# Masked cross-attention with residual, then a top-2 mixture-of-experts layer

A Trainium2 kernel in raw Bass, and a series of changes to it. Each change is traced through the code, then its result is given.

A sweep of 75 ticks runs 64 tiles of 128 tokens through normalisation, masked attention, a residual add and router logits, with each engine working on a tile at a different stage. Every four tiles, the router's two choices become row numbers, and the gpsimd queue scatters the finished rows of `xe` into `x1_rows`, grouped by first expert. Rows behind each expert's last token, and 128 rows at `NOWHERE`, are filled from `pad`, whose `SKIP` indices make later scatters drop them. Two passes of 71 blocks then load 128 rows each, apply one expert, and scatter to `z_rows` and finally to `out`. Explicit semaphores order all engines and transfers, and `bi`, `bo` and the later buffers reuse the memory of the sweep's buffers.

## The inputs

The reference program's inputs, by name, type and shape:

~~~text
x: float32 [64, 128, 512]
ctx_2048: float32 [64, 128, 512]
mask_BxS2_bk0: bool [64, 128]
L0_ffn_G: float32 [512, 8]
L0_ffn_gate_w: float32 [8, 64, 512]
L0_ffn_up_w: float32 [8, 64, 512]
L0_ffn_down_w: float32 [8, 512, 64]
L0_ffn_lora_A: float32 [8, 16, 512]
L0_ffn_lora_B: float32 [8, 512, 16]
~~~

## The kernel

This version passes the check below.

~~~python
from contextlib import ExitStack
import numpy as np
import concourse.bass as bass
from concourse import mybir
F32 = mybir.dt.float32
BF16 = mybir.dt.bfloat16
I32 = mybir.dt.int32
U32 = mybir.dt.uint32
U8 = mybir.dt.uint8
ALU = mybir.AluOpType
ACT = mybir.ActivationFunctionType
AX = mybir.AxisListType
B, S, D = 64, 128, 512
P = 128
KD = D // P
E, FE, R = 8, 64, 16
TOK = B * S
EPS = 1e-5
BIG = 1e30
SCALE = 1.0 / np.sqrt(float(D))
TB = 4
NB = B // TB
REGION = TOK + 2 * P
NOWHERE = E // 2 * REGION
ROWS = NOWHERE + P
SKIP = 1 << 20
XW, MEAN, RSTD, W1, ROW1, W2, ROW2, TOKEN = 520, 512, 513, 514, 515, 516, 517, 518
ZW, H_AT, META = 1028, D, 2 * D
NMETA = 4
NQ = TOK // P + E - 1
GU = 2 * FE + R
KG = FE + R
WE = KD * GU + D
SWEEP = B + 11
TICKS = 2 * (NQ + 2)
RX, RC, RE = 11, 5, 16
RI, RO = 8, 8
IDENT, BEFORE, BASE, SIGN, BLOCK0, STEP, IOTA, UPTO, PART, IDS = 0, 128, 256, 264, 272, 280, 288, 296, 360, 361
NCONST = IDS + TB
def xattn_moe(nc, x, cc, mask, wd, g, consts, out):
    with ExitStack() as stack:
        def sb_of(held, name, shape, dt=F32):
            return held.enter_context(nc.sbuf_tensor(name, [P] + shape, dt))
        def sb(name, shape, dt=F32):
            return sb_of(stack, name, shape, dt)
        def sem(name):
            return stack.enter_context(nc.semaphore(name))
        def bank(name):
            return stack.enter_context(nc.psum_tensor(name, [P, 512], F32))
        banks = [bank(f"bank{i}") for i in range(8)]
        xT_ps, sc_ps, pT_ps, h2T_ps = banks[0], banks[1], banks[2], banks[5]
        rd_ps, rt_ps = banks[3:5], banks[6:8]
        hT_ps, gu_ps, gT_ps, y_ps = banks[0:2], banks[2:4], banks[4], banks[5:7]
        wd_sb = sb("wd_sb", [E, WE])
        wd_flat = wd_sb[:].rearrange("p e f -> p (e f)")
        g_sb = sb("g_sb", [KD, E])
        const_sb = sb("const_sb", [NCONST])
        ident = const_sb[:, IDENT:IDENT + P]
        before, ones, tile_of = sb("before", [P], BF16), sb("ones", [P], BF16), sb("tile_of", [B], BF16)
        nhalf, nhalf4 = sb("nhalf", [1]), sb("nhalf4", [TB])
        pad, zeros = sb("pad", [ZW]), sb("zeros", [S])
        t1 = sb("t1", [2, KG])
        counts, blocks = sb("counts", [2, E], I32), sb("blocks", [2, E], I32)
        ends2, ends, past = sb("ends2", [2, E, E]), sb("ends", [2, E]), sb("past", [2, E])
        begins, first_row = sb("begins", [2, E]), sb("first_row", [2, E + 1])
        jump, jumps = sb("jump", [2, E]), sb("jumps", [2])
        expert, table = sb("expert", [2]), sb("table", [4])
        table_i, fill_i = sb("table_i", [4, P], I32), sb("fill_i", [2 * E], I32)
        with ExitStack() as sweep:
            x_sb = sb_of(sweep, "x_sb", [RX, D])
            cc_sb = sb_of(sweep, "cc_sb", [RC, 2, D])
            mask_sb, any_sb = sb_of(sweep, "mask_sb", [S], U8), sb_of(sweep, "any_sb", [1])
            bias, valid = sb_of(sweep, "bias", [S], BF16), sb_of(sweep, "valid", [B])
            st1, mv1, var1, rstd1 = sb_of(sweep, "st1", [2, 6]), sb_of(sweep, "mv1", [2, TB, 2]), sb_of(sweep, "var1", [TB]), sb_of(sweep, "rstd1", [2, TB])
            neg1, shift1 = sb_of(sweep, "neg1", [TB]), sb_of(sweep, "shift1", [2, TB])
            xn, xnT = sb_of(sweep, "xn", [2, D]), sb_of(sweep, "xnT", [2, KD, P])
            masked, rowmin = sb_of(sweep, "masked", [2, S]), sb_of(sweep, "rowmin", [2, 1])
            prob, rowsum, rinv = sb_of(sweep, "prob", [2, S]), sb_of(sweep, "rowsum", [2, 1]), sb_of(sweep, "rinv", [2, 1])
            pT = sb_of(sweep, "pT", [2, S])
            xe = sb_of(sweep, "xe", [RE, XW])
            st2, var2, shift2 = sb_of(sweep, "st2", [2, 6]), sb_of(sweep, "var2", [2, 1]), sb_of(sweep, "shift2", [2, 1])
            h2, h2T = sb_of(sweep, "h2", [2, D]), sb_of(sweep, "h2T", [2, KD, P])
            top, which = sb_of(sweep, "top", [TB, E]), sb_of(sweep, "which", [TB, E], U32)
            lexp, lsum, linv = sb_of(sweep, "lexp", [TB, E]), sb_of(sweep, "lsum", [TB]), sb_of(sweep, "linv", [TB])
            hot = sb_of(sweep, "hot", [2, TB + 1, 2 * E], BF16)
            place = sb_of(sweep, "place", [TB, 2, E])
        bi, bo = sb("bi", [RI, ZW]), sb("bo", [RO, ZW])
        hT = sb("hT", [2, KD, P])
        th, gg, ggT = sb("th", [2, FE]), sb("gg", [2, KG]), sb("ggT", [2, P])
        x1_rows = nc.dram_tensor("x1_rows", (ROWS, XW), F32).ap()
        z_rows = nc.dram_tensor("z_rows", (ROWS, ZW), F32).ap()
        out_rows = out.rearrange("b s d -> (b s) d")
        x_loaded = [sem(f"x_loaded{i}") for i in range(RX)]
        cc_loaded = [sem(f"cc_loaded{i}") for i in range(RC)]
        const_loaded, g_loaded, wd_loaded = map(sem, ("const_loaded", "g_loaded", "wd_loaded"))
        mask_loaded = sem("mask_loaded")
        set_up, pad_set, before_ready = sem("set_up"), sem("pad_set"), sem("before_ready")
        st1_done, mv1_ready, rstd1_step, xn_ready = map(sem, ("st1_done", "mv1_ready", "rstd1_step", "xn_ready"))
        xT_done, xnT_ready, scores_done = map(sem, ("xT_done", "xnT_ready", "scores_done"))
        any_ready, valid_done, valid_ready, bias_ready = map(sem, ("any_ready", "valid_done", "valid_ready", "bias_ready"))
        masked_ready, prob_ready, rinv_ready = map(sem, ("masked_ready", "prob_ready", "rinv_ready"))
        pT_done, pT_ready, readout_done, x1_ready = map(sem, ("pT_done", "pT_ready", "readout_done", "x1_ready"))
        st2_done, mv2_ready, rstd2_step, h2_ready = map(sem, ("st2_done", "mv2_ready", "rstd2_step", "h2_ready"))
        h2T_done, h2T_ready, logits_done = map(sem, ("h2T_done", "h2T_ready", "logits_done"))
        top_ready, which_ready, gap_ready, lexp_ready, hot_ready = map(sem, ("top_ready", "which_ready", "gap_ready", "lexp_ready", "hot_ready"))
        lsum_ready, linv_ready, count_done, signed_ready, place_step, row_ready, seen_ready, token_ready = map(
            sem, ("lsum_ready", "linv_ready", "count_done", "signed_ready", "place_step", "row_ready", "seen_ready", "token_ready"))
        x1_scattered = [sem(f"x1_scattered{i}") for i in range(RE // TB)]
        total_done, tab_step, table_ready, tabT_done, tabT_ready, fill_ready = map(
            sem, ("total_done", "tab_step", "table_ready", "tabT_done", "tabT_ready", "fill_ready"))
        padded1, padded2 = sem("padded1"), sem("padded2")
        block_loaded = [sem(f"block_loaded{i}") for i in range(RI)]
        block_stored = [sem(f"block_stored{i}") for i in range(RO)]
        h_ready, hT_done, hT_ready, gu_done, th_ready, t1_ready, gg_ready, ggT_done, ggT_ready, y_done, meta_ready, z_ready = map(
            sem, ("h_ready", "hT_done", "hT_ready", "gu_done", "th_ready", "t1_ready", "gg_ready", "ggT_done", "ggT_ready",
                  "y_done", "meta_ready", "z_ready"))
        def stored_before(q, s):
            return 16 * len(range(s, q, RO))
        norm_groups = [(0, 1), (1, TB)] + [(n, n + TB) for n in range(TB, B, TB)]
        def norms_done(n):
            return 4 * next(i + 1 for i, (lo, hi) in enumerate(norm_groups) if n < hi)
        def in_sweep(t, stage):
            return 0 <= t - stage < B
        def in_tick(t, stage):
            k, q = divmod(t - stage, NQ + 2)
            return k * NQ + q if 0 <= k < 2 and q < NQ else None
        block = stack.enter_context(nc.Block())
        @block.sync
        def _(sp):
            def load_x(n):
                if n >= RX:
                    sp.wait_ge(x1_ready, n - RX + 1)
                sp.dma_start(x_sb[:, n % RX, :], x[n]).then_inc(x_loaded[n % RX], 16)
            def load_cc(n):
                if n >= RC:
                    sp.wait_ge(readout_done, n - RC + 1)
                sp.dma_start(cc_sb[:, n % RC, :, :], cc[n]).then_inc(cc_loaded[n % RC], 16)
            load_x(0)
            load_x(1)
            load_x(2)
            load_cc(0)
            load_x(3)
            load_x(4)
            load_cc(1)
            load_x(5)
            load_cc(2)
            load_x(6)
            load_cc(3)
            load_x(7)
            load_x(8)
            load_cc(4)
            load_x(9)
            load_x(10)
            for n in range(5, B):
                if n + 6 < B:
                    load_x(n + 6)
                load_cc(n)
                if n % 4 == 0 and n // 4 - 2 in range(E):
                    e = n // 4 - 2
                    sp.dma_start(wd_sb[:, e, :], wd[:, e, :]).then_inc(wd_loaded, 16)
            def pad_z():
                for e in range(E):
                    at = sp.value_load(fill_i[0:1, E + e:E + e + 1], min_val=0, max_val=NOWHERE - P)
                    sp.dma_start(z_rows[bass.ds(at, P), :], pad[:]).then_inc(padded2, 16)
                sp.dma_start(z_rows[NOWHERE:NOWHERE + P, :], pad[:]).then_inc(padded2, 16)
            def load_block(q, rows, width):
                k, at = divmod(q, NQ)
                first = sp.value_load(table_i[0:1, 2 + k, at:at + 1], min_val=0, max_val=NOWHERE)
                if q >= RI:
                    sp.wait_ge(z_ready, q - RI + 1)
                sp.dma_start(bi[:, q % RI, 0:width], rows[bass.ds(first, P), :]).then_inc(block_loaded[q % RI], 16)
            sp.wait_ge(tabT_ready, 1)
            for i in range(RE // TB):
                sp.wait_ge(x1_scattered[i], 16 * RE * (B // RE) // (RE // TB))
            sp.wait_ge(padded1, 16 * (E + 1))
            for q in range(NQ):
                load_block(q, x1_rows, XW)
                if q == RI:
                    pad_z()
            sp.wait_ge(padded2, 16 * (E + 1))
            for s in range(RO):
                sp.wait_ge(block_stored[s], stored_before(NQ, s))
            for q in range(NQ, 2 * NQ):
                load_block(q, z_rows, ZW)
            for s in range(RO):
                sp.wait_ge(block_stored[s], stored_before(2 * NQ, s))
        @block.tensor
        def _(pe):
            def turn_x(n):
                pe.wait_ge(xn_ready, n + 1)
                if n >= 1:
                    pe.wait_ge(xnT_ready, n)
                for k in range(KD):
                    mm = pe.transpose(xT_ps[:, k * P:(k + 1) * P], xn[:, n % 2, k * P:(k + 1) * P], ident)
                mm.then_inc(xT_done, 1)
            def scores(n):
                pe.wait_ge(xnT_ready, n + 1)
                pe.wait_ge(cc_loaded[n % RC], 16 * (n // RC + 1))
                if n >= 1:
                    pe.wait_ge(masked_ready, n)
                else:
                    pe.wait_ge(bias_ready, 1)
                    pe.wait_ge(before_ready, 1)
                pe.matmul(sc_ps[:, 0:S], tile_of[0:B, n:n + 1].broadcast_to([B, S]), bias[0:B, :], start=True, stop=False)
                for k in range(KD):
                    mm = pe.matmul(sc_ps[:, 0:S], xnT[:, n % 2, k, :], cc_sb[:, n % RC, 1, k * S:(k + 1) * S], start=False, stop=(k == KD - 1))
                mm.then_inc(scores_done, 1)
            def turn_prob(n):
                pe.wait_ge(prob_ready, n + 1)
                if n >= 1:
                    pe.wait_ge(pT_ready, n)
                pe.transpose(pT_ps[:, 0:S], prob[:, n % 2, :], ident).then_inc(pT_done, 1)
            def readout(n):
                pe.wait_ge(pT_ready, n + 1)
                if n >= 2:
                    pe.wait_ge(x1_ready, n - 1)
                pe.matmul(rd_ps[n % 2][:], pT[:, n % 2, :], cc_sb[:, n % RC, 0, :], start=True, stop=True).then_inc(readout_done, 1)
            def turn_h2(n):
                pe.wait_ge(h2_ready, n + 1)
                if n >= 1:
                    pe.wait_ge(h2T_ready, n)
                for k in range(KD):
                    mm = pe.transpose(h2T_ps[:, k * P:(k + 1) * P], h2[:, n % 2, k * P:(k + 1) * P], ident)
                mm.then_inc(h2T_done, 1)
            def logits(n):
                m, b = divmod(n, TB)
                pe.wait_ge(h2T_ready, n + 1)
                if n == 0:
                    pe.wait_ge(g_loaded, 16)
                    pe.wait_ge(valid_ready, 1)
                if b == 0 and m >= 2:
                    pe.wait_ge(signed_ready, m - 1)
                for k in range(KD):
                    mm = pe.matmul(rt_ps[m % 2][:, b * E:(b + 1) * E], h2T[:, n % 2, k, :], g_sb[:, k, :], start=(k == 0), stop=(k == KD - 1))
                mm.then_inc(logits_done, 1)
            def rank(m):
                i, width = m % 2, 2 * E
                counted = rt_ps[i][:, 64:64 + TB * width]
                pe.wait_ge(hot_ready, m + 1)
                pe.wait_ge(seen_ready, m + 1)
                if m == 0:
                    pe.wait_ge(before_ready, 2)
                chosen = hot[:, i, 0:TB, :].rearrange("p b f -> p (b f)")
                pe.matmul(counted, before[:], chosen, start=True, stop=False)
                for back in range(1, TB):
                    pe.matmul(counted[:, back * width:], ones[:], chosen[:, 0:(TB - back) * width], start=False, stop=False)
                pe.matmul(counted, ones[:], hot[:, i, TB:TB + 1, :].broadcast_to([P, TB, width]), start=False, stop=True).then_inc(count_done, 1)
            pe.wait_ge(const_loaded, 16)
            pe.wait_ge(any_ready, 1)
            pe.matmul(rt_ps[0][:, 0:B], any_sb[0:B, :].broadcast_to([B, P]), ident[0:B, 0:B], start=True, stop=True).then_inc(valid_done, 1)
            for t in range(SWEEP):
                if in_sweep(t, 1):
                    scores(t - 1)
                if in_sweep(t, 2):
                    turn_prob(t - 2)
                if in_sweep(t, 0):
                    turn_x(t)
                if in_sweep(t, 5):
                    logits(t - 5)
                if in_sweep(t, 10) and (t - 10) % TB == 0:
                    rank((t - 10) // TB)
                if in_sweep(t, 2):
                    readout(t - 2)
                if in_sweep(t, 4):
                    turn_h2(t - 4)
            pe.wait_ge(seen_ready, NB + 1)
            pe.matmul(rt_ps[NB % 2][:, 0:2 * E], ones[:], hot[:, NB % 2, TB, :], start=True, stop=True).then_inc(total_done, 1)
            pe.wait_ge(table_ready, 1)
            for k in range(4):
                mm = pe.matmul(rt_ps[1][0:1, k * P:(k + 1) * P], table[:, k:k + 1], ident, start=True, stop=True)
            mm.then_inc(tabT_done, 1)
            def turn_h(q):
                if q < NQ:
                    pe.wait_ge(h_ready, q + 1)
                    h = bo[:, q % RO, H_AT:H_AT + D]
                else:
                    pe.wait_ge(block_loaded[q % RI], 16 * (q // RI + 1))
                    h = bi[:, q % RI, H_AT:H_AT + D]
                if q >= 2:
                    pe.wait_ge(hT_ready, q - 1)
                for k in range(KD):
                    mm = pe.transpose(hT_ps[q % 2][:, k * P:(k + 1) * P], h[:, k * P:(k + 1) * P], ident)
                mm.then_inc(hT_done, 1)
            def expert_at(q):
                k, at = divmod(q, NQ)
                return pe.value_load(table_i[0:1, k, at:at + 1], min_val=0, max_val=(E - 1) * WE)
            def gate_up(q, at):
                pe.wait_ge(hT_ready, q + 1)
                if q >= 2:
                    pe.wait_ge(gg_ready, q - 1)
                for k in range(KD):
                    mm = pe.matmul(gu_ps[q % 2][:, 0:GU], hT[:, q % 2, k, :], wd_flat[:, bass.ds(at + k * GU, GU)], start=(k == 0), stop=(k == KD - 1))
                mm.then_inc(gu_done, 1)
            def turn_gated(q):
                pe.wait_ge(gg_ready, q + 1)
                if q >= 1:
                    pe.wait_ge(ggT_ready, q)
                pe.transpose(gT_ps[0:KG, 0:P], gg[:, q % 2, :], ident).then_inc(ggT_done, 1)
            def down(q, at):
                pe.wait_ge(ggT_ready, q + 1)
                if q >= 2:
                    pe.wait_ge(z_ready, q - 1)
                pe.matmul(y_ps[q % 2][:], ggT[0:KG, q % 2, :], wd_flat[0:KG, bass.ds(at + KD * GU, D)], start=True, stop=True).then_inc(y_done, 1)
            pe.wait_ge(tabT_ready, 1)
            pe.wait_ge(wd_loaded, 16 * E)
            experts = {}
            for t in range(TICKS):
                turn, into, back = in_tick(t, 0), in_tick(t, 1), in_tick(t, 2)
                if turn is not None:
                    experts[turn] = expert_at(turn)
                if turn is not None:
                    turn_h(turn)
                if back is not None:
                    turn_gated(back)
                if into is not None:
                    gate_up(into, experts[into])
                if back is not None:
                    down(back, experts.pop(back))
        @block.scalar
        def _(act):
            def keep_xT(n):
                act.wait_ge(xT_done, n + 1)
                if n >= 2:
                    act.wait_ge(scores_done, n - 1)
                act.copy(xnT[:, n % 2, :, :], xT_ps[:].rearrange("p (k s) -> p k s", k=KD)).then_inc(xnT_ready, 1)
            def keep_pT(n):
                act.wait_ge(pT_done, n + 1)
                if n >= 2:
                    act.wait_ge(readout_done, n - 1)
                act.activation(pT[:, n % 2, :], pT_ps[:, 0:S], ACT.Copy, scale=valid[:, n:n + 1]).then_inc(pT_ready, 1)
            def keep_h2T(n):
                act.wait_ge(h2T_done, n + 1)
                if n >= 2:
                    act.wait_ge(logits_done, n - 1)
                act.copy(h2T[:, n % 2, :, :], h2T_ps[:].rearrange("p (k s) -> p k s", k=KD)).then_inc(h2T_ready, 1)
            def normalise_x1(n):
                act.wait_ge(rstd2_step, 3 * n + 3)
                if n >= 2:
                    act.wait_ge(h2T_done, n - 1)
                act.activation(h2[:, n % 2, :], xe[:, n % RE, 0:D], ACT.Identity, scale=xe[:, n % RE, RSTD:RSTD + 1],
                               bias=shift2[:, n % 2, :]).then_inc(h2_ready, 1)
            def normalise_x(n):
                m, b = divmod(n, TB)
                act.wait_ge(rstd1_step, norms_done(n))
                if n >= 2:
                    act.wait_ge(xT_done, n - 1)
                act.activation(xn[:, n % 2, :], x_sb[:, n % RX, :], ACT.Identity, scale=rstd1[:, m % 2, b:b + 1],
                               bias=shift1[:, m % 2, b:b + 1]).then_inc(xn_ready, 1)
            def softmax_exp(n):
                act.wait_ge(masked_ready, n + 1)
                if n >= 2:
                    act.wait_ge(pT_done, n - 1)
                    act.wait_ge(rinv_ready, n - 1)
                act.activation(prob[:, n % 2, :], masked[:, n % 2, :], ACT.Exp, scale=-1.0, bias=rowmin[:, n % 2, :],
                               accum_out=rowsum[:, n % 2, :]).then_inc(prob_ready, 1)
            def router_exp(m):
                act.wait_ge(gap_ready, m + 1)
                act.activation(lexp[:], lexp[:], ACT.Exp).then_inc(lexp_ready, 1)
            act.dma_start(mask_sb[0:B, :], mask).then_inc(mask_loaded, 16)
            act.dma_start(const_sb[:], consts).then_inc(const_loaded, 16)
            act.dma_start(g_sb[:], g).then_inc(g_loaded, 16)
            act.wait_ge(const_loaded, 16)
            act.copy(tile_of[:], ident[:, 0:B]).then_inc(before_ready, 1)
            act.copy(before[:], const_sb[:, BEFORE:BEFORE + P]).then_inc(before_ready, 1)
            normalise_x(0)
            act.wait_ge(valid_done, 1)
            act.copy(valid[:], rt_ps[0][:, 0:B]).then_inc(valid_ready, 1)
            for t in range(SWEEP):
                if in_sweep(t, 2):
                    keep_pT(t - 2)
                if in_sweep(t, 1):
                    softmax_exp(t - 1)
                if in_sweep(t, 0):
                    keep_xT(t)
                if in_sweep(t, 9) and (t - 9) % TB == 0:
                    router_exp((t - 9) // TB)
                if in_sweep(t, 3):
                    normalise_x1(t - 3)
                if in_sweep(t, -1):
                    normalise_x(t + 1)
                if in_sweep(t, 4):
                    keep_h2T(t - 4)
            def pad_x1():
                act.wait_ge(pad_set, 2)
                act.wait_ge(fill_ready, 1)
                for e in range(E):
                    at = act.value_load(fill_i[0:1, e:e + 1], min_val=0, max_val=NOWHERE - P)
                    act.dma_start(x1_rows[bass.ds(at, P), :], pad[:, 0:XW]).then_inc(padded1, 16)
                act.dma_start(x1_rows[NOWHERE:NOWHERE + P, :], pad[:, 0:XW]).then_inc(padded1, 16)
            act.wait_ge(tabT_done, 1)
            act.copy(table_i[0:1, :, :], rt_ps[1][0:1, :].rearrange("p (k q) -> p k q", k=4)).then_inc(tabT_ready, 1)
            pad_x1()
            def keep_hT(q):
                act.wait_ge(hT_done, q + 1)
                if q >= 2:
                    act.wait_ge(gu_done, q - 1)
                act.copy(hT[:, q % 2, :, :], hT_ps[q % 2][:].rearrange("p (k s) -> p k s", k=KD)).then_inc(hT_ready, 1)
            def half_tanh(q):
                act.wait_ge(gu_done, q + 1)
                if q >= 2:
                    act.wait_ge(t1_ready, q - 1)
                act.activation(th[:, q % 2, :], gu_ps[q % 2][:, 0:FE], ACT.Tanh, scale=0.5).then_inc(th_ready, 1)
            def keep_gated(q):
                act.wait_ge(ggT_done, q + 1)
                if q >= 2:
                    act.wait_ge(y_done, q - 1)
                act.copy(ggT[0:KG, q % 2, :], gT_ps[0:KG, 0:P]).then_inc(ggT_ready, 1)
            for t in range(TICKS):
                turn, into, back = in_tick(t, 0), in_tick(t, 1), in_tick(t, 2)
                if turn is not None:
                    keep_hT(turn)
                if back is not None:
                    keep_gated(back)
                if into is not None:
                    half_tanh(into)
        @block.vector
        def _(dve):
            def stats_x(n):
                m, b = divmod(n, TB)
                dve.wait_ge(x_loaded[n % RX], 16 * (n // RX + 1))
                if n >= 2:
                    dve.wait_ge(mv1_ready, n - 1)
                dve.bn_stats(st1[:, n % 2, :], x_sb[:, n % RX, :]).then_inc(st1_done, 1)
                if m >= 2:
                    dve.wait_ge(rstd1_step, norms_done(n - 2 * TB))
                dve.wait_ge(st1_done, n + 1)
                dve.bn_aggr(mv1[:, m % 2, b, :], st1[:, n % 2, :]).then_inc(mv1_ready, 1)
            def mask_rows():
                dve.wait_ge(mask_loaded, 16)
                dve.tensor_reduce(any_sb[0:B, :], mask_sb[0:B, :], AX.X, ALU.max).then_inc(any_ready, 1)
                dve.wait_ge(any_ready, 1)
                dve.tensor_scalar(bias[0:B, :], mask_sb[0:B, :], any_sb[0:B, :], BIG, ALU.subtract, ALU.mult).then_inc(bias_ready, 1)
            def mask_scores(n):
                dve.wait_ge(scores_done, n + 1)
                if n >= 2:
                    dve.wait_ge(prob_ready, n - 1)
                dve.tensor_tensor_reduce(masked[:, n % 2, :], sc_ps[:, 0:S], zeros[:], -SCALE, 3e38, ALU.add, ALU.min,
                                         rowmin[:, n % 2, :]).then_inc(masked_ready, 1)
            def row_weights(n):
                dve.wait_ge(prob_ready, n + 1)
                if n >= 2:
                    dve.wait_ge(x1_ready, n - 1)
                dve.reciprocal(rinv[:, n % 2, :], rowsum[:, n % 2, :]).then_inc(rinv_ready, 1)
            def add_readout(n):
                m, b = divmod(n, TB)
                dve.wait_ge(rinv_ready, n + 1)
                dve.wait_ge(readout_done, n + 1)
                if n >= RE and b == 0:
                    slots = RE // TB
                    dve.wait_ge(x1_scattered[m % slots], 16 * TB * (m // slots))
                dve.scalar_tensor_tensor(out=xe[:, n % RE, 0:D], in0=rd_ps[n % 2][:], scalar=rinv[:, n % 2, :], in1=x_sb[:, n % RX, :],
                                         op0=ALU.mult, op1=ALU.add).then_inc(x1_ready, 1)
            def stats_x1(n):
                dve.wait_ge(x1_ready, n + 1)
                if n >= 2:
                    dve.wait_ge(mv2_ready, n - 1)
                dve.bn_stats(st2[:, n % 2, :], xe[:, n % RE, 0:D]).then_inc(st2_done, 1)
                dve.wait_ge(st2_done, n + 1)
                dve.bn_aggr(xe[:, n % RE, MEAN:RSTD + 1], st2[:, n % 2, :]).then_inc(mv2_ready, 1)
            def slots_of(m):
                at = TB * m % RE
                return slice(at, at + TB)
            def pick(m):
                ps = rt_ps[m % 2]
                dve.wait_ge(logits_done, TB * m + TB)
                if m >= 1:
                    dve.wait_ge(lexp_ready, m)
                for b in range(TB):
                    op = dve.max(top[:, b, :], ps[:, b * E:(b + 1) * E])
                op.then_inc(top_ready, 1)
                dve.wait_ge(top_ready, m + 1)
                if m >= 1:
                    dve.wait_ge(hot_ready, m)
                for b in range(TB):
                    op = dve.max_index(which[:, b, :], top[:, b, :], ps[:, b * E:(b + 1) * E])
                op.then_inc(which_ready, 1)
            def choose(m):
                dve.wait_ge(which_ready, m + 1)
                dve.tensor_tensor(hot[:, m % 2, 0:TB, :].rearrange("p b (k e) -> p b k e", k=2),
                                  which[:, :, 0:2].rearrange("p b (k o) -> p b k o", o=1).broadcast_to([P, TB, 2, E]),
                                  const_sb[:, IOTA:IOTA + E].rearrange("p (b k e) -> p b k e", b=1, k=1).broadcast_to([P, TB, 2, E]),
                                  ALU.is_equal).then_inc(hot_ready, 1)
                dve.tensor_tensor(lexp[:], top[:], top[:, :, 0:1].broadcast_to([P, TB, E]), ALU.subtract).then_inc(gap_ready, 1)
            def seen(m):
                dve.wait_ge(hot_ready, m + 1)
                with nc.allow_low_precision(reason="counts of at most B tokens are exact in bf16"):
                    dve.tensor_reduce(hot[:, 1 - m % 2, TB, :], hot[:, m % 2, :, :].rearrange("p b f -> p f b"), AX.X, ALU.add).then_inc(seen_ready, 1)
            def weigh(m):
                dve.wait_ge(lexp_ready, m + 1)
                dve.tensor_reduce(lsum[:], lexp[:], AX.X, ALU.add).then_inc(lsum_ready, 1)
                dve.wait_ge(lsum_ready, m + 1)
                dve.reciprocal(linv[:], lsum[:]).then_inc(linv_ready, 1)
                dve.wait_ge(linv_ready, m + 1)
                dve.scalar_tensor_tensor(out=xe[:, slots_of(m), W1:W2 + 1:2], in0=lexp[:, :, 0:2], scalar=0.5,
                                         in1=linv[:].rearrange("p (b o) -> p b o", o=1).broadcast_to([P, TB, 2]),
                                         op0=ALU.mult, op1=ALU.mult)
            def locate(m):
                ps = rt_ps[m % 2][:, 64:64 + 2 * E * TB].rearrange("p (b k e) -> p (b k) e", b=TB, k=2)
                sign = const_sb[:, SIGN:SIGN + E].rearrange("p (b e) -> p b e", b=1).broadcast_to([P, 2 * TB, E])
                dve.wait_ge(count_done, m + 1)
                if m >= 1:
                    dve.wait_ge(row_ready, m)
                dve.tensor_tensor(place[:].rearrange("p b k e -> p (b k) e"), ps, sign, ALU.mult).then_inc(signed_ready, 1)
            def find_rows(m):
                dve.wait_ge(place_step, 2 * m + 2)
                with nc.allow_low_precision(reason="one row number and zeros, exact in float32"):
                    dve.tensor_reduce(xe[:, slots_of(m), ROW1:ROW2 + 1:2].bitcast(I32), place[:], AX.X, ALU.add).then_inc(row_ready, 1)
            dve.memset(hot[:, 0, TB, :], 0.0).then_inc(seen_ready, 1)
            dve.memset(zeros[:], 0.0)
            stats_x(0)
            mask_rows()
            for n in range(1, 5):
                stats_x(n)
            for t in range(SWEEP):
                if in_sweep(t, -5):
                    stats_x(t + 5)
                if in_sweep(t, 1):
                    mask_scores(t - 1)
                if in_sweep(t, 9) and (t - 9) % TB == 0:
                    pick((t - 9) // TB)
                    choose((t - 9) // TB)
                    seen((t - 9) // TB)
                if in_sweep(t, 10) and (t - 10) % TB == 0:
                    locate((t - 10) // TB)
                    weigh((t - 10) // TB)
                if in_sweep(t, 11) and (t - 11) % TB == 0:
                    find_rows((t - 11) // TB)
                if in_sweep(t, 2):
                    row_weights(t - 2)
                    add_readout(t - 2)
                    stats_x1(t - 2)
            def of_expert(at):
                return const_sb[:, at:at + E].rearrange("p (k e) -> p k e", k=1).broadcast_to([P, 2, E])
            total = rt_ps[NB % 2][:, 0:2 * E].rearrange("p (k e) -> p k e", k=2)
            upto = const_sb[:, UPTO:UPTO + E * E].rearrange("p (k e f) -> p k e f", k=1, e=E).broadcast_to([P, 2, E, E])
            q_here = const_sb[:, PART:PART + 1]
            dve.memset(first_row[:, :, E], float(NOWHERE))
            dve.wait_ge(total_done, 1)
            dve.tensor_scalar(counts[:], total, float(P - 1), None, ALU.add).then_inc(tab_step, 1)
            dve.tensor_tensor(begins[:], total, of_expert(SIGN), ALU.mult).then_inc(tab_step, 1)
            dve.wait_ge(tab_step, 1)
            dve.tensor_scalar(blocks[:], counts[:], 7, None, ALU.logical_shift_right).then_inc(tab_step, 1)
            dve.wait_ge(tab_step, 2)
            dve.tensor_tensor(fill_i[:].rearrange("p (k e) -> p k e", k=2), begins[:], of_expert(BLOCK0), ALU.add).then_inc(fill_ready, 1)
            dve.wait_ge(tab_step, 3)
            dve.tensor_tensor(ends2[:], blocks[:].rearrange("p k (o e) -> p k o e", o=1).broadcast_to([P, 2, E, E]), upto, ALU.mult).then_inc(tab_step, 1)
            dve.wait_ge(tab_step, 4)
            dve.tensor_reduce(ends[:], ends2[:], AX.X, ALU.add).then_inc(tab_step, 1)
            dve.wait_ge(tab_step, 5)
            dve.wait_ge(fill_ready, 1)
            dve.tensor_tensor(begins[:], ends[:], blocks[:], ALU.subtract).then_inc(tab_step, 1)
            dve.tensor_scalar(past[:], ends[:], q_here, None, ALU.is_le).then_inc(tab_step, 1)
            dve.wait_ge(tab_step, 6)
            dve.scalar_tensor_tensor(out=begins[:], in0=begins[:], scalar=q_here, in1=of_expert(STEP), op0=ALU.subtract, op1=ALU.mult).then_inc(tab_step, 1)
            dve.wait_ge(tab_step, 7)
            dve.tensor_reduce(expert[:], past[:], AX.X, ALU.add).then_inc(tab_step, 1)
            dve.wait_ge(tab_step, 8)
            dve.tensor_tensor(first_row[:, :, 0:E], begins[:], of_expert(BLOCK0), ALU.add).then_inc(tab_step, 1)
            dve.wait_ge(tab_step, 9)
            dve.tensor_scalar(table[:, 0:2], expert[:], float(E - 1), float(WE), ALU.min, ALU.mult).then_inc(tab_step, 1)
            dve.wait_ge(tab_step, 10)
            dve.tensor_tensor(jump[:], first_row[:, :, 1:], first_row[:, :, 0:E], ALU.subtract).then_inc(tab_step, 1)
            dve.wait_ge(tab_step, 12)
            dve.tensor_tensor(jump[:], jump[:], past[:], ALU.mult).then_inc(tab_step, 1)
            dve.wait_ge(tab_step, 13)
            dve.tensor_reduce(jumps[:], jump[:], AX.X, ALU.add).then_inc(tab_step, 1)
            dve.wait_ge(tab_step, 14)
            dve.tensor_tensor(table[:, 2:4], jumps[:], first_row[:, :, 0], ALU.add).then_inc(table_ready, 1)
            def normalise(q):
                i, o = q % RI, q % RO
                dve.wait_ge(block_loaded[i], 16 * (q // RI + 1))
                if q >= RO:
                    dve.wait_ge(block_stored[o], stored_before(q, o))
                dve.tensor_scalar(bo[:, o, H_AT:H_AT + D], bi[:, i, 0:D], bi[:, i, MEAN:MEAN + 1], bi[:, i, RSTD:RSTD + 1],
                                  ALU.subtract, ALU.mult).then_inc(h_ready, 1)
            def gated(q):
                j = q % 2
                dve.wait_ge(th_ready, q + 1)
                if q >= 2:
                    dve.wait_ge(gg_ready, q - 1)
                dve.scalar_tensor_tensor(out=t1[:, j, 0:FE], in0=th[:, j, :], scalar=1.0, in1=gu_ps[j][:, 0:FE],
                                         op0=ALU.add, op1=ALU.mult).then_inc(t1_ready, 1)
                dve.wait_ge(t1_ready, q + 1)
                if q >= 2:
                    dve.wait_ge(ggT_done, q - 1)
                dve.tensor_tensor(gg[:, j, :], t1[:, j, :], gu_ps[j][:, FE:GU], ALU.mult).then_inc(gg_ready, 1)
            def add_expert(q):
                i, o = q % RI, q % RO
                meta, w = (W2, W1) if q < NQ else (META, META)
                if q >= NQ:
                    dve.wait_ge(block_stored[o], stored_before(q, o))
                dve.tensor_copy(bo[:, o, META:META + NMETA].bitcast(I32), bi[:, i, meta:meta + NMETA].bitcast(I32)).then_inc(meta_ready, 1)
                dve.wait_ge(y_done, q + 1)
                dve.scalar_tensor_tensor(out=bo[:, o, 0:D], in0=y_ps[q % 2][:], scalar=bi[:, i, w:w + 1], in1=bi[:, i, 0:D],
                                         op0=ALU.mult, op1=ALU.add).then_inc(z_ready, 1)
            dve.memset(t1[:, :, FE:KG], 2.0)
            normalise(0)
            normalise(1)
            for t in range(TICKS):
                into, back = in_tick(t, 1), in_tick(t, 2)
                if into is not None:
                    gated(into)
                if back is not None:
                    add_expert(back)
                if t + 2 < NQ:
                    normalise(t + 2)
        @block.gpsimd
        def _(pool):
            def norms_x(i):
                lo, hi = norm_groups[i]
                m, b = divmod(lo, TB)
                own = slice(b, b + hi - lo)
                pool.wait_ge(mv1_ready, hi)
                if i >= 1:
                    pool.wait_ge(rstd1_step, 4 * i)
                pool.tensor_scalar(var1[:, own], mv1[:, m % 2, own, 1], EPS, None, ALU.add).then_inc(rstd1_step, 1)
                pool.tensor_scalar(neg1[:, own], mv1[:, m % 2, own, 0], -1.0, None, ALU.mult).then_inc(rstd1_step, 1)
                if m >= 2:
                    pool.wait_ge(xn_ready, TB * (m - 1))
                pool.wait_ge(rstd1_step, 4 * i + 2)
                pool.tensor_tensor(rstd1[:, m % 2, own], var1[:, own], nhalf4[:, own], ALU.pow).then_inc(rstd1_step, 1)
                pool.wait_ge(rstd1_step, 4 * i + 3)
                pool.tensor_tensor(shift1[:, m % 2, own], neg1[:, own], rstd1[:, m % 2, own], ALU.mult).then_inc(rstd1_step, 1)
            def rstd_x1(n):
                at = xe[:, n % RE, RSTD:RSTD + 1]
                pool.wait_ge(mv2_ready, n + 1)
                if n >= 2:
                    pool.wait_ge(rstd2_step, 3 * (n - 1))
                pool.tensor_scalar(var2[:, n % 2, :], at, EPS, None, ALU.add).then_inc(rstd2_step, 1)
                pool.wait_ge(rstd2_step, 3 * n + 1)
                pool.tensor_tensor(at, var2[:, n % 2, :], nhalf[:], ALU.pow).then_inc(rstd2_step, 1)
                pool.wait_ge(rstd2_step, 3 * n + 2)
                if n >= 2:
                    pool.wait_ge(h2_ready, n - 1)
                pool.tensor_scalar(shift2[:, n % 2, :], xe[:, n % RE, MEAN:MEAN + 1], at, -1.0, ALU.mult, ALU.mult).then_inc(rstd2_step, 1)
            def places(m):
                base = const_sb[:, BASE:BASE + E].rearrange("p (b e) -> p b e", b=1).broadcast_to([P, 2 * TB, E])
                spots = place[:].rearrange("p b k e -> p (b k) e")
                at = TB * m % RE
                pool.wait_ge(signed_ready, m + 1)
                pool.tensor_tensor(spots, spots, base, ALU.add).then_inc(place_step, 1)
                pool.wait_ge(place_step, 2 * m + 1)
                pool.tensor_tensor(spots, spots, hot[:, m % 2, 0:TB, :].rearrange("p b (k e) -> p (b k) e", k=2), ALU.mult).then_inc(place_step, 1)
                pool.tensor_scalar(xe[:, at:at + TB, TOKEN].bitcast(I32), const_sb[:, IDS:IDS + TB], float(TB * P * m), None, ALU.add).then_inc(token_ready, 1)
            def scatter_x1(n):
                m = n // TB
                pool.wait_ge(row_ready, m + 1)
                pool.wait_ge(token_ready, m + 1)
                pool.indirect_dma_start(
                    out=x1_rows[:, :], out_offset=bass.IndirectOffsetOnAxis(ap=xe[:, n % RE, ROW1:ROW1 + 1].bitcast(I32), axis=0),
                    in_=xe[:, n % RE, :], in_offset=None, bounds_check=ROWS - 1, oob_is_err=False).then_inc(x1_scattered[m % (RE // TB)], 16)
            def scatter_block(q, rows, nrows, width, at):
                o = q % RO
                pool.wait_ge(z_ready, q + 1)
                pool.wait_ge(meta_ready, q + 1)
                pool.indirect_dma_start(
                    out=rows, out_offset=bass.IndirectOffsetOnAxis(ap=bo[:, o, META + at:META + at + 1].bitcast(I32), axis=0),
                    in_=bo[:, o, 0:width], in_offset=None, bounds_check=nrows - 1, oob_is_err=False).then_inc(block_stored[o], 16)
            pool.memset(nhalf[:], -0.5)
            pool.memset(nhalf4[:], -0.5).then_inc(set_up, 1)
            pool.memset(xe[:, :, TOKEN + 1:XW], 0.0)
            pool.memset(ones[:], 1.0).then_inc(set_up, 1)
            pool.memset(pad[:], 0.0).then_inc(pad_set, 1)
            pool.wait_ge(set_up, 2)
            norms_x(0)
            pool.wait_ge(pad_set, 1)
            pool.memset(pad[:, ROW2:ROW2 + 1].bitcast(I32), SKIP)
            pool.memset(pad[:, META + 1:META + 3].bitcast(I32), SKIP).then_inc(pad_set, 1)
            norms_x(1)
            for t in range(SWEEP + 4):
                if t % TB == 2 and t // TB + 1 < NB:
                    norms_x(t // TB + 2)
                if in_sweep(t, 10) and (t - 10) % TB == 0:
                    places((t - 10) // TB)
                if in_sweep(t, 2):
                    rstd_x1(t - 2)
                if in_sweep(t, 11):
                    scatter_x1(t - 11)
            for q in range(2 * NQ):
                if q < NQ:
                    scatter_block(q, z_rows[:, :], ROWS, ZW, 1)
                else:
                    scatter_block(q, out_rows, TOK, D, 2)
def kernel(x, ctx_2048, mask_BxS2_bk0, L0_ffn_G, L0_ffn_gate_w, L0_ffn_up_w, L0_ffn_down_w, L0_ffn_lora_A, L0_ffn_lora_B):
    import concourse.bacc as bacc
    from concourse.bass_utils import run_bass_kernel_spmd
    x, ctx = np.asarray(x), np.asarray(ctx_2048)
    mask = np.asarray(mask_BxS2_bk0)
    by_feature = ctx.transpose(0, 2, 1).reshape(B, KD, P, S).transpose(0, 2, 1, 3).reshape(B, P, D)
    cc = np.concatenate([ctx, by_feature], 2).reshape(B, P, 2, D)
    into = np.concatenate([np.asarray(w) for w in (L0_ffn_gate_w, L0_ffn_up_w, L0_ffn_lora_A)], 1)
    into = into.transpose(2, 0, 1).reshape(KD, P, E, GU).transpose(1, 2, 0, 3).reshape(P, E, KD * GU)
    back = np.concatenate([np.asarray(w).transpose(2, 0, 1) for w in (L0_ffn_down_w, L0_ffn_lora_B)], 0)
    wd = np.concatenate([into, np.concatenate([back, np.zeros((P - KG, E, D), np.float32)], 0)], 2)
    g = np.asarray(L0_ffn_G).reshape(KD, P, E).transpose(1, 0, 2)
    consts = np.zeros((P, NCONST), np.float32)
    consts[:, IDENT:IDENT + P] = np.eye(P)
    consts[:, BEFORE:BEFORE + P] = np.triu(np.ones((P, P)), 1)
    low, odd = np.arange(E) // 2 * REGION, np.arange(E) % 2
    consts[:, BASE:BASE + E] = low + odd * (REGION - 1)
    consts[:, SIGN:SIGN + E] = 1 - 2 * odd
    consts[:, BLOCK0:BLOCK0 + E] = low + odd * (REGION - P)
    consts[:, STEP:STEP + E] = P * (2 * odd - 1)
    consts[:, IOTA:IOTA + E] = np.arange(E)
    consts[:, UPTO:UPTO + E * E] = np.tril(np.ones((E, E))).reshape(-1)
    consts[:, PART] = np.arange(P)
    consts[:, IDS:IDS + TB] = np.arange(P)[:, None] + P * np.arange(TB)
    arrays = {"x": x, "cc": cc, "mask": mask, "wd": wd, "g": g, "consts": consts}
    arrays = {f"in_{n}": np.ascontiguousarray(a) for n, a in arrays.items()}
    nc = bacc.Bacc("TRN2", target_bir_lowering=False, num_devices=1)
    args = [nc.dram_tensor(n, a.shape, mybir.dt.from_np(a.dtype), kind="ExternalInput").ap() for n, a in arrays.items()]
    args.append(nc.dram_tensor("out_x", (B, S, D), F32, kind="ExternalOutput").ap())
    xattn_moe(nc, *args)
    return run_bass_kernel_spmd(nc, [arrays], core_ids=[0]).results[0]["out_x"]
~~~

## The check

Each version is built for the chip and then run in the instruction-level simulator with its race detector on. The run must end, and the outputs must be finite and agree with the reference within bounds. A version can fail by a data race (a PSUM bank conflict among them), a semaphore race, a deadlock, NaN or inf, wrong values, a read of memory that it has not written, or a refusal by the build. The simulator fills memory that was never written with NaN and refuses most reads of bytes that still belong to an earlier tile.

## Change 1, to the kernel above

~~~diff
--- before.py
+++ after.py
@@ -158,25 +158,34 @@
                 if n % 4 == 0 and n // 4 - 2 in range(E):
                     e = n // 4 - 2
                     sp.dma_start(wd_sb[:, e, :], wd[:, e, :]).then_inc(wd_loaded, 16)
-            def pad_z():
-                for e in range(E):
+            def pad_z(e):
+                if e < E:
                     at = sp.value_load(fill_i[0:1, E + e:E + e + 1], min_val=0, max_val=NOWHERE - P)
                     sp.dma_start(z_rows[bass.ds(at, P), :], pad[:]).then_inc(padded2, 16)
-                sp.dma_start(z_rows[NOWHERE:NOWHERE + P, :], pad[:]).then_inc(padded2, 16)
+                else:
+                    sp.dma_start(z_rows[NOWHERE:NOWHERE + P, :], pad[:]).then_inc(padded2, 16)
+            def pad_x1(e):
+                at = sp.value_load(fill_i[0:1, e:e + 1], min_val=0, max_val=NOWHERE - P)
+                sp.dma_start(x1_rows[bass.ds(at, P), :], pad[:, 0:XW]).then_inc(padded1, 16)
             def load_block(q, rows, width):
                 k, at = divmod(q, NQ)
                 first = sp.value_load(table_i[0:1, 2 + k, at:at + 1], min_val=0, max_val=NOWHERE)
                 if q >= RI:
                     sp.wait_ge(z_ready, q - RI + 1)
                 sp.dma_start(bi[:, q % RI, 0:width], rows[bass.ds(first, P), :]).then_inc(block_loaded[q % RI], 16)
+            sp.wait_ge(pad_set, 2)
+            sp.dma_start(x1_rows[NOWHERE:NOWHERE + P, :], pad[:, 0:XW]).then_inc(padded1, 16)
+            sp.wait_ge(fill_ready, 1)
+            for e in range(E // 2, E):
+                pad_x1(e)
             sp.wait_ge(tabT_ready, 1)
             for i in range(RE // TB):
                 sp.wait_ge(x1_scattered[i], 16 * RE * (B // RE) // (RE // TB))
             sp.wait_ge(padded1, 16 * (E + 1))
             for q in range(NQ):
                 load_block(q, x1_rows, XW)
-                if q == RI:
-                    pad_z()
+                if q >= RI and q % 2 == 0 and (q - RI) // 2 <= E:
+                    pad_z((q - RI) // 2)
             sp.wait_ge(padded2, 16 * (E + 1))
             for s in range(RO):
                 sp.wait_ge(block_stored[s], stored_before(NQ, s))
@@ -199,9 +208,9 @@
                 if n >= 1:
                     pe.wait_ge(masked_ready, n)
                 else:
-                    pe.wait_ge(bias_ready, 1)
+                    pe.wait_ge(bias_ready, 2)
                     pe.wait_ge(before_ready, 1)
-                pe.matmul(sc_ps[:, 0:S], tile_of[0:B, n:n + 1].broadcast_to([B, S]), bias[0:B, :], start=True, stop=False)
+                pe.matmul(sc_ps[:, 0:S], tile_of[:, n:n + 1].broadcast_to([P, S]), bias[:], start=True, stop=False)
                 for k in range(KD):
                     mm = pe.matmul(sc_ps[:, 0:S], xnT[:, n % 2, k, :], cc_sb[:, n % RC, 1, k * S:(k + 1) * S], start=False, stop=(k == KD - 1))
                 mm.then_inc(scores_done, 1)
@@ -383,12 +392,9 @@
             def pad_x1():
                 act.wait_ge(pad_set, 2)
                 act.wait_ge(fill_ready, 1)
-                for e in range(E):
+                for e in range(E // 2):
                     at = act.value_load(fill_i[0:1, e:e + 1], min_val=0, max_val=NOWHERE - P)
                     act.dma_start(x1_rows[bass.ds(at, P), :], pad[:, 0:XW]).then_inc(padded1, 16)
-                act.dma_start(x1_rows[NOWHERE:NOWHERE + P, :], pad[:, 0:XW]).then_inc(padded1, 16)
-            act.wait_ge(tabT_done, 1)
-            act.copy(table_i[0:1, :, :], rt_ps[1][0:1, :].rearrange("p (k q) -> p k q", k=4)).then_inc(tabT_ready, 1)
             pad_x1()
             def keep_hT(q):
                 act.wait_ge(hT_done, q + 1)
@@ -428,7 +434,9 @@
             def mask_rows():
                 dve.wait_ge(mask_loaded, 16)
                 dve.tensor_reduce(any_sb[0:B, :], mask_sb[0:B, :], AX.X, ALU.max).then_inc(any_ready, 1)
+                dve.memset(bias[:], 0.0).then_inc(bias_ready, 1)
                 dve.wait_ge(any_ready, 1)
+                dve.wait_ge(bias_ready, 1)
                 dve.tensor_scalar(bias[0:B, :], mask_sb[0:B, :], any_sb[0:B, :], BIG, ALU.subtract, ALU.mult).then_inc(bias_ready, 1)
             def mask_scores(n):
                 dve.wait_ge(scores_done, n + 1)
@@ -566,6 +574,8 @@
             dve.tensor_reduce(jumps[:], jump[:], AX.X, ALU.add).then_inc(tab_step, 1)
             dve.wait_ge(tab_step, 14)
             dve.tensor_tensor(table[:, 2:4], jumps[:], first_row[:, :, 0], ALU.add).then_inc(table_ready, 1)
+            dve.wait_ge(tabT_done, 1)
+            dve.tensor_copy(table_i[0:1, :, :], rt_ps[1][0:1, :].rearrange("p (k q) -> p k q", k=4)).then_inc(tabT_ready, 1)
             def normalise(q):
                 i, o = q % RI, q % RO
                 dve.wait_ge(block_loaded[i], 16 * (q // RI + 1))
~~~

The change splits the `x1_rows` fills between two queues, spreads `pad_z` over the block loads, widens the `bias` matmul to all partitions, and moves the `table_i` copy to the vector engine. Two things are to be checked: whether all of `bias` is written when `scores` passes `bias_ready`, and whether `tabT_ready` still orders `table_i` and the reuse of sweep buffers by `bi`.

`mask_rows` now raises `bias_ready` twice: with `dve.memset(bias[:], 0.0)` over 128 partitions, then with the `tensor_scalar` on `bias[0:B, :]`, which itself waits for count 1. `scores(0)` waits for 2, so all of `bias` is written. `act.copy(tile_of[:], ident[:, 0:B])` fills 128 partitions, and rows 64 to 127 of those identity columns are zero. The added partitions contribute zero times zero.

The vector engine raises `table_ready` before it waits for `tabT_done`, so the tensor engine can answer. Its copy then raises `tabT_ready`, which the tensor and sync queues still await before reading `table_i`. `tabT_done` stands behind every `scores`, `readout` and `turn_x`; `turn_x(63)` needed `xn_ready` at 64, which ends the scalar reads of `x_sb`. The vector reads precede the copy, and the `x1_scattered` waits cover `xe`. Thus `bi` lands on free bytes.

`padded1` gets 4 fills from the scalar queue and 5 from sync; `pad_z` runs at q = 8, 10, ..., 24, also 9 fills. Both waits ask for 144.

Verdict: it passes the check.

Result: the version passed the check.

## Change 2, to the kernel above

~~~diff
--- before.py
+++ after.py
@@ -523,8 +523,7 @@
                 if in_sweep(t, 10) and (t - 10) % TB == 0:
                     locate((t - 10) // TB)
                     weigh((t - 10) // TB)
-                if in_sweep(t, 11) and (t - 11) % TB == 0:
-                    find_rows((t - 11) // TB)
+                    find_rows((t - 10) // TB)
                 if in_sweep(t, 2):
                     row_weights(t - 2)
                     add_readout(t - 2)
~~~

The change moves `find_rows` on the vector engine one tick earlier, directly behind `locate` and `weigh` of the same group. Two things are to be checked: whether `places` can raise `place_step` without needing vector work queued behind `find_rows`, and whether the slots of `xe` that `find_rows` writes at that tick still belong to its own group of tokens.

At tick 10 + 4m the vector queue runs `locate(m)`, `weigh(m)`, then `find_rows(m)`, which waits for `place_step` at 2m + 2. On gpsimd that tick starts with `norms_x`, then `places(m)`. At t = 10, `norms_x(4)` needs `mv1_ready` at 16, raised by `stats_x(15)` at the head of the same vector tick, and `xn_ready` at 8, from scalar tick 6. The previous gpsimd tick needs `mv2_ready` at 8, from vector tick 9. `places(0)` itself needs `signed_ready`, raised by `locate(0)`. All of this stands ahead of `find_rows(0)`. For later groups every index shifts by four, the last three groups have no `norms_x`, and any `scatter_x1` ahead of `places(m)` waits for `row_ready` of earlier groups, so no circle forms.

`find_rows(m)` writes columns `ROW1` and `ROW2` of the four slots from 4m % 16. `add_readout` filled those slots at ticks 4m + 2 to 4m + 5. Their next owner, tile 4m + 16, arrives at tick 4m + 18 and first waits for `x1_scattered`. The slots therefore belong to group m. `weigh(m)` still precedes `find_rows(m)`, so `row_ready` follows the weights, and `locate(m + 1)` waits for it before reusing `place`.

Verdict: it passes the check.

Result: the version passed the check.

## Change 3, to the kernel above

~~~diff
--- before.py
+++ after.py
@@ -27,6 +27,7 @@
 XW, MEAN, RSTD, W1, ROW1, W2, ROW2, TOKEN = 520, 512, 513, 514, 515, 516, 517, 518
 ZW, H_AT, META = 1028, D, 2 * D
 NMETA = 4
+NPAD = 8
 NQ = TOK // P + E - 1
 GU = 2 * FE + R
 KG = FE + R
@@ -58,7 +59,7 @@
         ident = const_sb[:, IDENT:IDENT + P]
         before, ones, tile_of = sb("before", [P], BF16), sb("ones", [P], BF16), sb("tile_of", [B], BF16)
         nhalf, nhalf4 = sb("nhalf", [1]), sb("nhalf4", [TB])
-        pad, zeros = sb("pad", [ZW]), sb("zeros", [S])
+        pad, zeros = sb("pad", [NPAD]), sb("zeros", [S])
         t1 = sb("t1", [2, KG])
         counts, blocks = sb("counts", [2, E], I32), sb("blocks", [2, E], I32)
         ends2, ends, past = sb("ends2", [2, E, E]), sb("ends", [2, E]), sb("past", [2, E])
@@ -161,8 +162,8 @@
             def pad_z():
                 for e in range(E):
                     at = sp.value_load(fill_i[0:1, E + e:E + e + 1], min_val=0, max_val=NOWHERE - P)
-                    sp.dma_start(z_rows[bass.ds(at, P), :], pad[:]).then_inc(padded2, 16)
-                sp.dma_start(z_rows[NOWHERE:NOWHERE + P, :], pad[:]).then_inc(padded2, 16)
+                    sp.dma_start(z_rows[bass.ds(at, P), META:ZW], pad[:, 0:ZW - META]).then_inc(padded2, 16)
+                sp.dma_start(z_rows[NOWHERE:NOWHERE + P, META:ZW], pad[:, 0:ZW - META]).then_inc(padded2, 16)
             def load_block(q, rows, width):
                 k, at = divmod(q, NQ)
                 first = sp.value_load(table_i[0:1, 2 + k, at:at + 1], min_val=0, max_val=NOWHERE)
@@ -385,8 +386,8 @@
                 act.wait_ge(fill_ready, 1)
                 for e in range(E):
                     at = act.value_load(fill_i[0:1, e:e + 1], min_val=0, max_val=NOWHERE - P)
-                    act.dma_start(x1_rows[bass.ds(at, P), :], pad[:, 0:XW]).then_inc(padded1, 16)
-                act.dma_start(x1_rows[NOWHERE:NOWHERE + P, :], pad[:, 0:XW]).then_inc(padded1, 16)
+                    act.dma_start(x1_rows[bass.ds(at, P), D:XW], pad[:, 0:XW - D]).then_inc(padded1, 16)
+                act.dma_start(x1_rows[NOWHERE:NOWHERE + P, D:XW], pad[:, 0:XW - D]).then_inc(padded1, 16)
             act.wait_ge(tabT_done, 1)
             act.copy(table_i[0:1, :, :], rt_ps[1][0:1, :].rearrange("p (k q) -> p k q", k=4)).then_inc(tabT_ready, 1)
             pad_x1()
@@ -664,8 +665,8 @@
             pool.wait_ge(set_up, 2)
             norms_x(0)
             pool.wait_ge(pad_set, 1)
-            pool.memset(pad[:, ROW2:ROW2 + 1].bitcast(I32), SKIP)
-            pool.memset(pad[:, META + 1:META + 3].bitcast(I32), SKIP).then_inc(pad_set, 1)
+            pool.memset(pad[:].bitcast(I32)[:, 1:3], SKIP)
+            pool.memset(pad[:].bitcast(I32)[:, ROW2 - D:ROW2 - D + 1], SKIP).then_inc(pad_set, 1)
             norms_x(1)
             for t in range(SWEEP + 4):
                 if t % TB == 2 and t // TB + 1 < NB:
~~~

The change shrinks `pad` to eight columns and fills only the metadata columns of the padding rows in `x1_rows` and `z_rows`. Two things are to be checked: whether every data column of a padding row that `load_block` reads has been written, and whether the eight columns put `SKIP` at `ROW2` for the first pass and at `META + 1` and `META + 2` for the second.

`pad_x1` now writes `x1_rows[bass.ds(at, P), D:XW]` and the same eight columns at `NOWHERE`. The only other writer of `x1_rows` is `scatter_x1`, which reaches the 8192 rows numbered for tokens. Columns 0 to 511 of a padding row therefore have no writer. `load_block` in the first pass reads `rows[bass.ds(first, P), :]` with width `XW`, all 520 columns. Its 71 blocks take 9088 rows, so 896 of the rows read are padding, in partly filled blocks or at `NOWHERE`. The first such block brings 512 unwritten columns per padding row into `bi`, and unwritten memory holds NaN.

The eight columns of `pad` carry `SKIP` at 1, 2 and `ROW2 - D`, which is 5. Copied to `D:XW`, column 5 becomes 517, which is `ROW2`. Copied to `META:ZW`, columns 1 and 2 become `META + 1` and `META + 2`. The indices are right in both passes.

`pad_z` leaves columns `0:META` of `z_rows` unwritten in the same way, but `z_rows` is loaded only after all 71 blocks of `x1_rows`, so the first pass meets the NaN.

Verdict: it produces NaN or inf.

Result: the version produced NaN or inf.

~~~text
NonfiniteError: x1_rows has 53248 nan elements, 80%
~~~

## Change 4, on top of change 2

~~~diff
--- before.py
+++ after.py
@@ -27,6 +27,7 @@
 XW, MEAN, RSTD, W1, ROW1, W2, ROW2, TOKEN = 520, 512, 513, 514, 515, 516, 517, 518
 ZW, H_AT, META = 1028, D, 2 * D
 NMETA = 4
+NPAD = 8
 NQ = TOK // P + E - 1
 GU = 2 * FE + R
 KG = FE + R
@@ -58,7 +59,7 @@
         ident = const_sb[:, IDENT:IDENT + P]
         before, ones, tile_of = sb("before", [P], BF16), sb("ones", [P], BF16), sb("tile_of", [B], BF16)
         nhalf, nhalf4 = sb("nhalf", [1]), sb("nhalf4", [TB])
-        pad, zeros = sb("pad", [ZW]), sb("zeros", [S])
+        pad, zeros = sb("pad", [NPAD]), sb("zeros", [S])
         t1 = sb("t1", [2, KG])
         counts, blocks = sb("counts", [2, E], I32), sb("blocks", [2, E], I32)
         ends2, ends, past = sb("ends2", [2, E, E]), sb("ends", [2, E]), sb("past", [2, E])
@@ -161,8 +162,8 @@
             def pad_z():
                 for e in range(E):
                     at = sp.value_load(fill_i[0:1, E + e:E + e + 1], min_val=0, max_val=NOWHERE - P)
-                    sp.dma_start(z_rows[bass.ds(at, P), :], pad[:]).then_inc(padded2, 16)
-                sp.dma_start(z_rows[NOWHERE:NOWHERE + P, :], pad[:]).then_inc(padded2, 16)
+                    sp.dma_start(z_rows[bass.ds(at, P), META:ZW], pad[:, 0:ZW - META]).then_inc(padded2, 16)
+                sp.dma_start(z_rows[NOWHERE:NOWHERE + P, META:ZW], pad[:, 0:ZW - META]).then_inc(padded2, 16)
             def load_block(q, rows, width):
                 k, at = divmod(q, NQ)
                 first = sp.value_load(table_i[0:1, 2 + k, at:at + 1], min_val=0, max_val=NOWHERE)
@@ -239,7 +240,7 @@
                 pe.wait_ge(hot_ready, m + 1)
                 pe.wait_ge(seen_ready, m + 1)
                 if m == 0:
-                    pe.wait_ge(before_ready, 2)
+                    pe.wait_ge(before_ready, 1)
                 chosen = hot[:, i, 0:TB, :].rearrange("p b f -> p (b f)")
                 pe.matmul(counted, before[:], chosen, start=True, stop=False)
                 for back in range(1, TB):
@@ -385,8 +386,8 @@
                 act.wait_ge(fill_ready, 1)
                 for e in range(E):
                     at = act.value_load(fill_i[0:1, e:e + 1], min_val=0, max_val=NOWHERE - P)
-                    act.dma_start(x1_rows[bass.ds(at, P), :], pad[:, 0:XW]).then_inc(padded1, 16)
-                act.dma_start(x1_rows[NOWHERE:NOWHERE + P, :], pad[:, 0:XW]).then_inc(padded1, 16)
+                    act.dma_start(x1_rows[bass.ds(at, P), D:XW], pad[:, 0:XW - D]).then_inc(padded1, 16)
+                act.dma_start(x1_rows[NOWHERE:NOWHERE + P, D:XW], pad[:, 0:XW - D]).then_inc(padded1, 16)
             act.wait_ge(tabT_done, 1)
             act.copy(table_i[0:1, :, :], rt_ps[1][0:1, :].rearrange("p (k q) -> p k q", k=4)).then_inc(tabT_ready, 1)
             pad_x1()
@@ -663,16 +664,16 @@
             pool.wait_ge(set_up, 2)
             norms_x(0)
             pool.wait_ge(pad_set, 1)
-            pool.memset(pad[:, ROW2:ROW2 + 1].bitcast(I32), SKIP)
-            pool.memset(pad[:, META + 1:META + 3].bitcast(I32), SKIP).then_inc(pad_set, 1)
+            pool.memset(pad[:].bitcast(I32)[:, 1:3], SKIP)
+            pool.memset(pad[:].bitcast(I32)[:, ROW2 - D:ROW2 - D + 1], SKIP).then_inc(pad_set, 1)
             norms_x(1)
             for t in range(SWEEP + 4):
                 if t % TB == 2 and t // TB + 1 < NB:
                     norms_x(t // TB + 2)
+                if in_sweep(t, 2):
+                    rstd_x1(t - 2)
                 if in_sweep(t, 10) and (t - 10) % TB == 0:
                     places((t - 10) // TB)
-                if in_sweep(t, 2):
-                    rstd_x1(t - 2)
                 if in_sweep(t, 11):
                     scatter_x1(t - 11)
             for q in range(2 * NQ):
~~~

The change narrows `pad` and the fills to metadata columns, lowers the `before_ready` count in `rank`, and runs `rstd_x1` before `places`. Two things are to be checked: whether the waits among `rstd_x1`, `places`, `find_rows` and `stats_x1` form no cycle within a tick, and whether every column of a padding row that `load_block` reads has been written.

In the version it starts from, the vector queue at tick 10 runs `locate(0)`, `weigh(0)`, `find_rows(0)`, and only then `row_weights(8)`, `add_readout(8)` and `stats_x1(8)`. `find_rows(0)` waits for `place_step` at 2. Both increments come from `places(0)`, so the count is 0.

On gpsimd, tick 10 now runs `norms_x(4)`, then `rstd_x1(8)`, then `places(0)`. `rstd_x1(8)` waits for `mv2_ready` at 9. Ticks 2 to 9 ran `stats_x1(0)` to `stats_x1(7)`, so the count is 8. The ninth increment belongs to `stats_x1(8)`, queued behind `find_rows(0)`. The vector engine waits for `places(0)`, which stands behind `rstd_x1(8)`, which waits for the vector engine. The circle is closed, and the other queues stop as their inputs run out.

At the second place, columns `0:D` of the padding rows in `x1_rows` and `0:META` in `z_rows` have no writer, and `load_block` reads them. That fault is never reached, because the loads wait for scatters of the whole sweep, which stops at tick 10.

Verdict: it deadlocks.

Result: the version deadlocked.

~~~text
DeadlockException: Deadlock detected!
simulate(): machine quiescent with 6 timeline(s) still parked — deadlock:
  Core 0: DVE waits for PL, PL waits for DVE.
  Core 0: DVE is stuck at I-15379 (TensorReduce, kernel.py:508): place_step (Sem157) is 0 and must be >= 2. PL I-18582 (TensorTensor, kernel.py:641) would add 1, but comes 5 instructions after I-18574, where PL is stuck; 31 more instructions would add to it.
  Core 0: PL is stuck at I-18574 (EventSemaphore, just before kernel.py:629): mv2_ready (Sem142) is 8 and must be >= 9. DVE I-15390 (BNStatsAggregate, kernel.py:460) would add 1, but comes 7 instructions after I-15379, where DVE is stuck; 55 more instructions would add to it.
[cut]
~~~
